# A change to a kernel

A Trainium2 kernel in raw Bass. Each change is traced through the code before it is run; then its result is given, and at the end why.

## The kernel

This version passes the check below. Parts that the changes do not touch are left out, as marked.

~~~python
from contextlib import ExitStack
# ... lines 2 to 7 stand in the diff
ALU = mybir.AluOpType
ACT = mybir.ActivationFunctionType
AX = mybir.AxisListType
P = 128
NB, S, D = 4, 512, 256
H, HD = 16, 16
SC = 64
T = NB * S
NT = T // P
QT = S // P
KD = D // P
NE, FF = 8, 1024
KF = FF // P
HG = 4
NU = H // HG
UNITS = NB * NU
# ... lines 24 to 29 stand in the diff
Q_PART = (0, 0, 1, 1, 0, 2)
K_PART = (0, 1, 0, 1, 2, 0)
ROWS = HD * len(Q_PART)
MROWS = ROWS + 3
# ... lines 34 to 40 stand in the diff
    ctx = ExitStack()
    KB = 1024
    BASE = 16512
    R_CONST = BASE
    R_Q = R_CONST + 11 * KB + 768
    R_K = R_Q + 64 * KB
    R_V = R_K + 64 * KB
    R_O = R_V + 16 * KB
# ... lines 49 to 51 left out
    place = {}
    def sb(name, cols, dt, region, rows=P):
        width = cols * (2 if dt == BF16 else 4)
        at = place.get(region, region)
        place[region] = at + (width + 31) // 32 * 32
        return nc.alloc_sbuf_tensor_at(name, [rows, cols], dt, offset=at)
    def sem(name):
        return ctx.enter_context(nc.semaphore(name))
    def ds(start, n):
        return slice(start, start + n) if isinstance(start, int) else bass.ds(start, n)
# ... lines 62 to 67 stand in the diff
    ltri = sb("ltri", P, BF16, R_CONST)
    onesb = sb("onesb", P, BF16, R_CONST)
# ... lines 70 to 72 left out
    numbers = sb("numbers", NSLOT, F32, R_CONST, 1)
# ... lines 74 to 84 left out
    more = sb("more", NE, F32, R_CONST)
# ... lines 86 to 93 left out
    wide = sb("wide", NSLOT * NE, F32, R_CONST, 1)
    wide2 = sb("wide2", NSLOT * NE, F32, R_CONST, 1)
# ... lines 96 to 109 stand in the diff
    vu = [None, None]
    for i in (1, 0):
        vu[i] = sb(f"vu{i}", QT * H * VW, F32, R_K)
    xTb = [sb(f"xTb{b}", KD * S, F32, R_K) for b in range(NB)]
    assert place[R_K] <= R_K + 32 * KB
    oT = sb("oT", NB * NU * S, F32, R_O)
    probs = [sb(f"probs{i}", S, F32, R_P) for i in range(8)]
    Y_REG = R_K + 48 * KB
# ... lines 118 to 124 stand in the diff
    place[LATE] = LATE
    wo_s = sb("wo_s", wn, F32, LATE)
# ... lines 127 to 139 left out
    place[X_REG] = X_REG
# ... lines 141 to 149 left out
    place[X_REG] = X_REG + 16 * KB
# ... lines 151 to 153 left out
    place[R_P] = R_P
    probs2 = [sb(f"probs2_{i}", S, F32, R_P) for i in range(8)]
    assert place[X_REG] <= LATE
    place[Y_REG] = Y_REG
    osb = [sb(f"osb{i}", D, F32, Y_REG) for i in range(2)]
    o2 = [sb(f"o2_{i}", D, F32, Y_REG) for i in range(2)]
    ybuf = [sb(f"ybuf{i}", D, F32, Y_REG) for i in range(QT)]
    xTs = sb("xTs", KD * S, F32, Y_REG)
    rec = [sb(f"rec{i}", H, F32, Y_REG) for i in range(2)]
    bst = [sb(f"bst{i}", 6, F32, Y_REG) for i in range(QT)]
    mv = sb("mv", 2 * QT, F32, Y_REG)
# ... lines 165 to 171 stand in the diff
    w1c = [sb(f"w1c{i}", KD * FF, F32, R_O) for i in range(2)]
    hidT = [sb(f"hidT{i}", FF, F32, R_O) for i in range(2)]
# ... lines 174 to 176 left out
    mt = sb("mt", 2 * NSLOT, F32, R_O)
# ... lines 178 to 184 left out
    ps = ctx.enter_context(nc.psum_tensor("ps", [P, 8, 512], F32))
# ... lines 186 to 190 left out
    s_w = [sem(f"w{n}_loaded") for n in "qkv"]
    s_pad = sem("pad_ready")
    s_padded = sem("metas_padded")
    s_late = sem("late_weights_loaded")
# ... lines 195 to 243 left out
    s_planned = sem("plan_ready")
    s_we = sem("expert_weights_loaded")
    s_mt = [sem(f"meta_loaded_{n}") for n in range(len(META_GROUPS))]
    s_g = [sem(f"x_gathered_{n}") for n in range(2)]
    s_tpx = sem("tile_x_turned")
# ... lines 249 to 255 stand in the diff
    s_fin = [sem(f"sums_loaded_{b}") for b in range(NB)]
    s_fs = sem("final_stats")
# ... lines 258 to 264 left out
    s_out = sem("output_stored")
    s_xT = [sem(f"xT_loaded_{b}") for b in range(NB)]
# ... lines 267 to 279 stand in the diff
    s_e = sem("scores_ready")
    s_exp = sem("probs_ready")
# ... lines 282 to 290 left out
    def max_slot(w, k):
        turned = w if k >= TURN_AT else max(w - 1, 0)
        return TILES * w + k + turned
# ... lines 294 to 310 stand in the diff
            for r in range(3):
# ... lines 312 to 323 stand in the diff
            sp.dma_start(xTb[b][:, :].rearrange("p (k n) -> p k n", k=KD),
                         xT.rearrange("(k p) n -> p k n", p=P)[:, :, b * S:(b + 1) * S]).then_inc(s_xT[b], 16)
        def load_w(w_s, w, s):
            sp.dma_start(w_s[:, :].rearrange("p (k n) -> p k n", k=KD), w.rearrange("(k p) n -> p k n", p=P)).then_inc(s, 16)
        load_w(wq_s, wqT, s_w[0])
        load_w(wk_s, wkT, s_w[1])
        load_w(wv_s, wvT, s_w[2])
        load_x(1)
        sp.wait_ge(s_pad, 1)
        sp.dma_start(metas.rearrange("(p a) c -> p (a c)", p=P), pad_meta[:, :]).then_inc(s_padded, 16)
        def load_residual(b):
# ... lines 335 to 345 stand in the diff
            for b_s, bias, rows in ((bv_s, xbv, SC), (bo_s, xbo, P)):
# ... lines 347 to 370 stand in the diff
        sp.wait_ge(s_k2st, 16)
        for g, r in enumerate(K_PART):
            sp.dma_start(k2st[HD * g:HD * g + HD, :].rearrange("d (h t) -> d h t", h=H),
                         scrk2[:, r].rearrange("(h d) t -> d h t", d=HD)).then_inc(s_k2, 16)
        for b in range(NB):
# ... lines 376 to 382 left out
            for g, r in enumerate(Q_PART):
                sp.dma_start(qst[HD * g:HD * g + HD, ds(b * H * S, H * S)].rearrange("d (h t) -> d h t", h=H),
# ... lines 385 to 417 stand in the diff
        for b in range(NB):
            sp.dma_start(xr_v[:, QT * b:QT * (b + 1), :], acc_v[:, QT * b:QT * (b + 1), :]).then_inc(s_fin[b], 16)
# ... lines 420 to 423 left out
    @block.gpsimd
    def _(pool):
# ... lines 426 to 435 stand in the diff
        pool.tensor_copy(identb[:, :], identf[:, :]).then_inc(s_ident, 1)
        def copy(to, of):
            v = one[0:of.shape[0], :]
            for _ in of.shape[2:]:
                v = v.unsqueeze(1)
            return pool.tensor_tensor(to, of, v.to_broadcast(list(of.shape)), ALU.mult)
# ... lines 442 to 453 stand in the diff
        def fill(ins):
            filled[0] += 1
# ... lines 456 to 474 left out
        def split_q2(b):
            pool.wait_ge(s_q2c[2], b + 1)
            p_v = parts2[:, :].rearrange("p (m r t) -> p m r t", m=KD, r=3)
            pool.tensor_tensor(p_v[:, :, 2, :], q2t[:, :].rearrange("p (m t) -> p m t", m=KD), p_v[:, :, 1, :],
                               ALU.subtract).then_inc(s_q2c[3], 1)
        pool.wait_ge(s_pv, NB * NU * QT)
# ... lines 481 to 530 left out
        def gather(t):
            for group, (lo, hi) in enumerate(META_GROUPS):
                if t == lo:
                    pool.wait_ge(s_mt[group], 16 * (hi - lo))
# ... lines 535 to 539 left out
        def scatter(t):
# ... lines 541 to 543 left out
            pool.indirect_dma_start(acc, bass.IndirectOffsetOnAxis(slot_meta(t, 0).bitcast(U32), 0),
                                    yw[t % 2][:, :], None, **checked(),
                                    compute_op=ALU.add).then_inc(s_sc, 16)
# ... lines 547 to 555 left out
        for b in range(NB):
            sl = slice(QT * b, QT * (b + 1))
# ... lines 558 to 560 left out
            pool.tensor_tensor(fmr[:, sl], fnm[:, sl], frs[:, sl], ALU.mult).then_inc(s_fm, 1)
    @block.scalar
# ... lines 563 to 596 stand in the diff
        def copy_xT(ph, b, pair):
            act.wait_ge(s_tp3[ph], 2 * b + pair + 1)
            act.activation(xTs[:, :].rearrange("p (k t) -> p k t", k=KD)[:, :, 2 * P * pair:2 * P * (pair + 1)],
                           ps[:, 6, :].rearrange("p (k t) -> p k t", k=KD), ACT.Copy).then_inc(s_xTs[ph], 1)
        q_v = parts2[:, :].rearrange("p (m r t) -> p m r t", m=KD, r=3)
        q2t_v = q2t[:, :].rearrange("p (m t) -> p m t", m=KD)
        def q2_out(b, m):
            act.wait_ge(s_q2, 2 * b + m + 1)
            act.wait_ge(s_q2c[3], b)
            act.activation(q2t[:, m * S:(m + 1) * S], ps[:, 7 - m, :], ACT.Identity, bias=bq4_s[:, m:m + 1],
                           scale=SCALE).then_inc(s_q2t, 1)
        def q2_part1(b):
            act.wait_ge(s_q2t, 2 * b + 2)
            act.wait_ge(s_q2st, 16 * b)
            act.activation(q_v[:, :, 0, :], q2t_v, ACT.Copy).then_inc(s_q2c[0], 1)
        def q2_part2(b):
            act.wait_ge(s_q2c[1], b + 1)
            act.activation(q_v[:, :, 1, :], q2t_v, ACT.Copy).then_inc(s_q2c[2], 1)
# ... lines 615 to 635 left out
        def exps2(b):
            for h in range(H):
                act.wait_ge(s_e2, H * b + h + 1)
                if h % HG == 0 and not (isinstance(b, int) and h < 8):
                    act.wait_ge(s_pv2, NU * b + h // HG - 1)
# ... lines 641 to 666 left out
        def copy_xtT(t, j):
            act.wait_ge(s_tpx, t + 1)
            act.activation(xtT[j % 2][:, :], ps[:, 6, 0:D], ACT.Copy).then_inc(s_xtT, 1)
        def gelu(t, j):
            act.wait_ge(s_mm1, t + 1)
# ... lines 672 to 691 stand in the diff
            if t + 2 < NSLOT:
                copy_xtT(t + 2, t + 2)
        for n in range(NT - QT):
            act.wait_ge(s_fm, n // QT + 1)
            act.activation(xr[:, n * D:(n + 1) * D], xr[:, n * D:(n + 1) * D], ACT.Identity, bias=fmr[:, n:n + 1],
                           scale=frs[:, n:n + 1]).then_inc(s_fn, 1)
    @block.vector
    def _(dve):
        def row_max(w, k):
            n, (qt, i) = max_slot(w, k), divmod(k, HG)
            dve.wait_ge(s_mready, n + 1)
            dve.tensor_reduce(nmx[w % 2][:, QT * i + qt:QT * i + qt + 1], ps[:, n % 3, :], AX.X, ALU.max,
                              negate=True).then_inc(s_mfree, 1)
        def max_T(w):
# ... lines 706 to 713 stand in the diff
                row_max(w, k)
            if w > 0 and k == TURN_AT - 1 and w < UNITS:
# ... lines 716 to 734 stand in the diff
            dve.tensor_tensor(v2all[:, :].rearrange("p (b n) -> p b n", b=NB),
                              bank(0, 2)[0:SC, :].rearrange("p (b n) -> p b n", b=NB),
                              bv_s[:, :].unsqueeze(1).to_broadcast([SC, NB, D]), ALU.add).then_inc(s_v2, 1)
            dve.tensor_scalar(bq4_s[:, :], bq_s[:, :], SCALE, None, ALU.mult).then_inc(s_bq4, 1)
        def context_k():
            dve.wait_ge(s_c, 2)
            for m in range(KD):
                dve.tensor_scalar(k2t[:, m * NB * SC:(m + 1) * NB * SC], ps[:, 2, m * NB * SC:(m + 1) * NB * SC],
                                  bk_s[:, m:m + 1], None, ALU.add).then_inc(s_k2c[0], 1)
# ... lines 744 to 748 left out
            dve.tensor_tensor(k2t_v, k2t_v, k_v[:, :, 0, :], ALU.subtract).then_inc(s_k2c[2], 1)
            dve.wait_ge(s_k2c[2], 1)
            dve.tensor_copy(k_v[:, :, 1, :], k2t_v).then_inc(s_k2c[3], 1)
            dve.wait_ge(s_k2c[3], 1)
            dve.tensor_tensor(k_v[:, :, 2, :], k2t_v, k_v[:, :, 1, :], ALU.subtract).then_inc(s_k2c[4], 1)
# ... lines 754 to 770 stand in the diff
                context_k()
        o_out(UNITS - 1)
        def norm_o(ph, n):
            o_v = ps[:, n % 2, :].rearrange("p (h c) -> p h c", c=VW)
            dve.wait_ge(s_tp1[ph], n + 1)
            dve.reciprocal(rec[n % 2][:, :].unsqueeze(2), o_v[:, :, HD:HD + 1]).then_inc(s_rec[ph], 1)
            dve.wait_ge(s_rec[ph], n + 1)
            dve.tensor_tensor(osb[n % 2][:, :].rearrange("p (h d) -> p h d", d=HD), o_v[:, :, 0:HD],
                              rec[n % 2][:, :].unsqueeze(2).to_broadcast([P, H, HD]), ALU.mult).then_inc(s_on[ph], 1)
        def add_residual(ph, n):
# ... lines 781 to 784 left out
            dve.tensor_tensor(ybuf[t][:, :], ps[:, 4 + n % 2, 0:D], xr[:, n * D:(n + 1) * D], ALU.add).then_inc(s_y[ph], 1)
# ... lines 786 to 789 left out
            if t == QT - 1:
                dve.wait_ge(s_mv[ph], n + 1)
                dve.tensor_scalar(ve[:, :], mv[:, :].rearrange("p (t c) -> p t c", c=2)[:, :, 1], EPS, None,
                                  ALU.add).then_inc(s_ve[ph], 1)
        def normalise(ph, b):
            dve.wait_ge(s_rstd[ph], b + 1)
            for t in range(QT):
                n = QT * b + t
                dve.tensor_scalar(xr[:, n * D:(n + 1) * D], ybuf[t][:, :], mv[:, 2 * t:2 * t + 1], rstd[:, t:t + 1],
                                  ALU.subtract, ALU.mult).then_inc(s_xn[ph], 1)
# ... lines 800 to 841 left out
        def max2_T(b, at=6):
# ... lines 843 to 952 left out
        plan_step(dve.tensor_tensor(wt, numbers[:, :].unsqueeze(2).to_broadcast(tne),
                                    ends[:, :].unsqueeze(1).to_broadcast(tne), ALU.is_ge))
        plan_step(dve.tensor_reduce(planf[0][:, :], wt, AX.X, ALU.add))
        plan_step(dve.tensor_scalar(planf[0][:, :], planf[0][:, :], float(NE - 1), None, ALU.min))
        plan_step(dve.tensor_copy(plan[0][:, :], planf[0][:, :]))
        plan_step(dve.tensor_tensor(wt2, wt, spare[:, :].unsqueeze(1).to_broadcast(tne), ALU.mult))
        plan_step(dve.tensor_reduce(planf[1][:, :], wt2, AX.X, ALU.add))
# ... lines 960 to 980 stand in the diff
            sl = slice(QT * b, QT * (b + 1))
            dve.wait_ge(s_fin[b], 16)
# ... lines 983 to 989 left out
            dve.tensor_scalar(fve[:, sl], var, EPS, None, ALU.add).then_inc(s_fv, 1)
            dve.tensor_scalar(fnm[:, sl], mean, -1.0, None, ALU.mult).then_inc(s_fv, 1)
        dve.wait_ge(s_fm, NB)
        for n in range(NT - QT, NT):
            dve.tensor_scalar(xr[:, n * D:(n + 1) * D], xr[:, n * D:(n + 1) * D], frs[:, n:n + 1], fmr[:, n:n + 1],
                              ALU.mult, ALU.add).then_inc(s_fl, 1)
    @block.tensor
    def _(pe):
# ... lines 998 to 1009 stand in the diff
            pe.matmul(ps[0:TILES, n % 3, 0:P], nmx[w % 2][:, :], identf[:, :], start=True, stop=True).then_inc(s_mready, 1)
        def maxima(t):
            w, k = divmod(t, TILES)
            if w < UNITS:
                max_tile(w, k)
            if w > 0 and k == TURN_AT - 1 and w < UNITS:
# ... lines 1016 to 1059 stand in the diff
            if kt == 0:
                pe.wait_ge(s_oev, u)
            if u % NU == 0 and kt % 2 == 0:
                pe.wait_ge(s_vev, 2 * b + kt // 2 + 1)
            pe.wait_ge(s_exp, HG * (g + 1))
            for i in range(HG):
                at = (kt * H + u % NU * HG + i) * VW
                mm = pe.matmul(ps[VW * i:VW * (i + 1), 7, :], vu[b % 2][:, at:at + VW], probs[g % 2 * HG + i][:, :],
                               start=(kt == 0), stop=(kt == QT - 1))
            mm.then_inc(s_pv, 1)
        def context_v():
            pe.wait_ge(s_late, 16 * LATE_LOADS)
            pe.wait_ge(s_mfree, LAST_SLOT + 1)
            for b in range(NB):
                for k in range(KD):
                    mm = pe.matmul(ps[0:SC, b // 2, (b % 2) * D:(b % 2 + 1) * D],
                                   ctx_s[:, k * NB * SC + b * SC:k * NB * SC + (b + 1) * SC],
                                   xwv_s[:, k * D:(k + 1) * D], start=(k == 0), stop=(k == KD - 1))
            mm.then_inc(s_c, 1)
        def context_k():
            for m in range(KD):
                for k in range(KD):
# ... lines 1082 to 1104 stand in the diff
                context_k()
        pv(UNITS * QT - 1)
        pe.wait_ge(s_oev, UNITS)
        def turn_o(ph, n):
            if n >= 2:
                pe.wait_ge(s_on[ph], n - 1)
            for g in range(NU):
                mm = pe.transpose(ps[:, n % 2, g * P:(g + 1) * P],
                                  oT[:, (n // QT * NU + g) * S + n % QT * P:(n // QT * NU + g) * S + (n % QT + 1) * P],
                                  identf[:, :])
            mm.then_inc(s_tp1[ph], 1)
        def turn_back(ph, n):
# ... lines 1117 to 1119 left out
            for k in range(KD):
                mm = pe.transpose(ps[:, 2 + n % 2, k * P:(k + 1) * P], osb[n % 2][:, k * P:(k + 1) * P], identf[:, :])
            mm.then_inc(s_tp2[ph], 1)
        def out_proj(ph, n):
# ... lines 1124 to 1126 left out
            for k in range(KD):
                mm = pe.matmul(ps[:, 4 + n % 2, 0:D], o2[n % 2][:, k * P:(k + 1) * P],
                               (wo_s, xwo_s)[ph][:, k * D:(k + 1) * D], start=(k == 0), stop=(k == KD - 1))
            mm.then_inc(s_op[ph], 1)
        def turn_x(ph, b, pair):
# ... lines 1132 to 1134 left out
            for i in range(2):
                n = QT * b + 2 * pair + i
                for k in range(KD):
                    mm = pe.transpose(ps[:, 6, k * 2 * P + i * P:k * 2 * P + (i + 1) * P],
# ... lines 1139 to 1150 left out
        def q2_proj(b, m):
            pe.wait_ge(s_xTs[0], 2 * b + 2)
            pe.wait_ge(s_q2t, 2 * b)
            for k in range(KD):
                mm = pe.matmul(ps[:, 7 - m, :], xwq_s[:, k * D + m * P:k * D + (m + 1) * P],
# ... lines 1156 to 1163 left out
        def max2_tile(b, t):
# ... lines 1165 to 1167 left out
            for h in range(H):
                mm = pe.matmul(ps[:, slot + h // 8, (h % 8) * SC:(h % 8 + 1) * SC],
# ... lines 1170 to 1172 left out
        def max2_turn(b, at=6):
            pe.wait_ge(s_m2p, b + 1)
            pe.wait_ge(s_m2c, b)
            for g in range(2):
                mm = pe.transpose(ps[:, at, :].bitcast(BF16)[0:3 * 8 * QT, g * P:(g + 1) * P],
# ... lines 1178 to 1184 left out
        def pv2(b, g):
            pe.wait_ge(s_exp2, H * b + HG * (g + 1))
            pe.wait_ge(s_oev2, NU * b + g + 1)
            for h in range(HG * g, HG * (g + 1)):
                mm = pe.matmul(ps[VW * (h % HG):VW * (h % HG + 1), 7, :], v2u[:, h * VW:(h + 1) * VW],
# ... lines 1190 to 1242 left out
        def logits(b, tiles):
# ... lines 1244 to 1246 left out
            for t in tiles:
                for k in range(KD):
                    mm = pe.matmul(ps[:, 7, t * NE:(t + 1) * NE], xTs[:, k * S + t * P:k * S + (t + 1) * P],
                                   rw_s[:, k * NE:(k + 1) * NE], start=(k == 0), stop=(k == KD - 1))
            if tiles[-1] == QT - 1:
                mm.then_inc(s_lg, 1)
        def positions(b):
            pe.wait_ge(s_rt, RT * b + SEL_STEP)
            at = 64
# ... lines 1256 to 1259 left out
            pe.matmul(ps[:, 7, at:at + QT * NE].rearrange("p (t e) -> p t e", e=NE), onesb[:, :],
                      base[:, :].unsqueeze(1).to_broadcast([P, QT, NE]), start=False, stop=True).then_inc(s_pos, 1)
        pe.wait_ge(s_fill, FILLED)
        pe.wait_ge(s_oev2, NB * NU + 1)
# ... lines 1264 to 1270 left out
        def turn_tile(t, j, turn):
            pe.wait_ge(s_g[j % 2], 16 * (turn + 1))
            if not (isinstance(t, int) and t == 0):
                pe.wait_ge(s_xtT, t)
# ... lines 1275 to 1283 stand in the diff
            for f in range(KF):
                for k in range(KD):
                    mm = pe.matmul(ps[:, 2 * (j % 2) + f // 4, f % 4 * P:(f % 4 + 1) * P],
                                   w1c[j % 2][:, k * FF + f * P:k * FF + (f + 1) * P], xtT[j % 2][:, k * P:(k + 1) * P],
                                   start=(k == 0), stop=(k == KD - 1))
            mm.then_inc(s_mm1, 1)
        def expert_out(t, j):
            e = pe.value_load(plan[0][0:1, ds(t, 1)], min_val=0, max_val=NE - 1)
            pe.wait_ge(s_h, t + 1)
            if not (isinstance(t, int) and t < 2):
# ... lines 1294 to 1311 stand in the diff
        with pe.Fori(1, NSLOT // 4) as i:
            for j in range(4):
                tile(4 * i + j, j, i)
        for t in range(NSLOT // 4 * 4, NSLOT):
            tile(t, t % 4, t // 4)
    ctx.close()
def kernel(x, ctx_1024, L0_attn_w_q, L0_attn_w_k, L0_attn_w_v, L0_attn_w_o, L0_xattn_wq, L0_xattn_bq, L0_xattn_wk,
# ... lines 1319 to 1323 left out
    rows = x.reshape(T, D)
# ... lines 1325 to 1341 left out
~~~

## The check

Each version is built for the chip and then run in the instruction-level simulator with its race detector on. The run must end, and the outputs must be finite and agree with the reference within bounds. A version can fail by a data race, a semaphore race, a deadlock, NaN or inf, wrong values, a read of memory that it has not written, or a refusal by the build. The simulator fills memory that was never written with NaN and refuses most reads of bytes that still belong to an earlier tile. The race detector takes semaphore waits and drains, with what follows from them, as order. Queue order serves between TensorE's matmuls and transposes, except in the row-tile case below; on another engine it does not order a compute instruction's write after an earlier compute instruction's read, whatever the distance. It also counts as data races, when nothing orders them, two engines on one PSUM bank and 32-partition quadrant, reads included; two matmuls from different row tiles of one tiling mode into one bank and quadrant; and two Pool instructions in which different Q7 cores both read or both write the same 16 partitions, the cores being counted from each operand's start partition. A wait on an engine's compute instruction covers its earlier compute instructions. Most reads of SBUF or PSUM bytes last written under another tensor's name are refused, padding included.

## Change 1, to the kernel above

~~~diff
--- before.py
+++ after.py
@@ -2,6 +2,7 @@
 import concourse.bass as bass
 from concourse import mybir
 F32 = mybir.dt.float32
+F32R = mybir.dt.float32r
 BF16 = mybir.dt.bfloat16
 I32 = mybir.dt.int32
 U32 = mybir.dt.uint32
@@ -24,6 +25,9 @@
 TILES = HG * QT
 LEAD = 26
 TURN_AT = 3
+HIGHS = 2 * HD
+MAX_ROWS = 2
+PROJECTIONS = ("q0", "k0", "q1", "k1", "v0", "q2", "k2", "v1", "q3", "k3")
 VW = 32
 SCALE = HD ** -0.5
 EPS = 1e-5
@@ -34,7 +38,7 @@
 CAP = T // P
 NSLOT = (2 * T) // P + NE - 1
 PAD_BLOCK = NE * CAP
-META_GROUPS = ((0, 4), (4, 8), (8, NSLOT))
+META_GROUPS = tuple((t, min(t + 4, NSLOT)) for t in range(0, NSLOT, 4))
 NO_TOKEN = 2 * T
 def decoder_layer(nc, x, xT, ctxT, wqT, wkT, wvT, woT, xwq, xbq, xwk, xbk, xwv, xbv, xwo, xbo,
                   rwT, w1T, w2T, out):
@@ -62,6 +66,7 @@
     identf = sb("identf", P, F32, R_CONST)
     identb = sb("identb", P, BF16, R_CONST)
     onesrc = sb("onesrc", 512, BF16, R_CONST, 3)
+    onesr = sb("onesr", S // HG, F32, R_CONST, HG)
     one = sb("one", 1, F32, R_CONST)
     ahead = sb("ahead", 3, F32, R_CONST)
     halves = sb("halves", NT, F32, R_CONST)
@@ -96,14 +101,15 @@
     planf = [sb(f"planf{i}", NSLOT, F32, R_CONST, 1) for i in range(3)]
     plan = [sb(f"plan{i}", NSLOT, I32, R_CONST, 1) for i in range(2)]
     nmx = [sb(f"nmx{i}", TILES, F32, R_CONST) for i in range(2)]
-    mT = [sb(f"mT{i}", P, F32, R_CONST, TILES) for i in range(2)]
+    mT_hi = [sb(f"mT_hi{i}", P, F32R, R_CONST, TILES) for i in range(2)]
+    mT_lo = [sb(f"mT_lo{i}", P, F32R, R_CONST, TILES) for i in range(2)]
     halfsum = sb("halfsum", 2 * HG, F32, R_CONST)
-    own = sb("own", 2, F32, R_CONST)
-    own_q = sb("own_q", 2, F32, R_CONST)
-    spare_row = sb("spare_row", 2, F32, R_CONST)
+    half = sb("half", 2, F32, R_CONST)
+    sign = sb("sign", 1, F32, R_CONST)
+    not_low = sb("not_low", 1, F32, R_CONST)
+    quarter = sb("quarter", 1, F32, R_CONST)
     assert place[R_CONST] <= R_Q
-    qm = [sb(f"qm{u}", S, F32, R_Q) for u in range(UNITS)]
-    km = [sb(f"km{u}", S, F32, R_Q) for u in range(UNITS)]
+    qa, qb, ka, kb = ([sb(f"{n}{i}", S, F32R, R_Q) for i in range(2 * NU)] for n in ("qa", "qb", "ka", "kb"))
     assert place[R_Q] <= R_K
     place[R_Q] = R_Q
     qst = sb("qst", NB * H * S, BF16, R_Q, MROWS)
@@ -118,7 +124,9 @@
     wq_s = sb("wq_s", KD * D, F32, Y_REG)
     wk_s = sb("wk_s", KD * D, F32, Y_REG)
     wv_s = sb("wv_s", KD * D, F32, Y_REG)
-    wvu = sb("wvu", KD * D, F32, Y_REG)
+    wqd = sb("wqd", KD * NU * P, F32, Y_REG)
+    wkd = sb("wkd", KD * NU * P, F32, Y_REG)
+    assert place[Y_REG] <= R_V
     wn = D * KD
     xr = sb("xr", NT * D, F32, R_V)
     LATE = R_K + 32 * KB
@@ -165,7 +173,7 @@
     ve = sb("ve", QT, F32, Y_REG)
     rstd = sb("rstd", QT, F32, Y_REG)
     assert place[Y_REG] <= R_K + 64 * KB
-    EW = KD * FF + KF * D
+    EW = KF * D
     place[R_Q] = R_Q
     wexp = sb("wexp", NE * EW, F32, R_Q)
     place[R_O] = R_O
@@ -249,7 +257,7 @@
     s_xtT = sem("tile_x_copied")
     s_mm1 = sem("hidden_ready")
     s_h = sem("gelu_ready")
-    s_w1c = [sem(f"w1_copied_{k}") for k in range(KD)]
+    s_w1c = [sem(f"w1_loaded_{k}") for k in range(2)]
     s_mm2 = sem("expert_out_ready")
     s_yw = sem("weighted_out_ready")
     s_sc = sem("outputs_added")
@@ -267,13 +275,18 @@
     s_ident = sem("ident_ready")
     s_const = sem("const_ready")
     s_half = sem("half_sums_ready")
-    s_own = sem("row_masks_ready")
-    s_wvu = sem("wv_columns_by_unit")
+    s_sign = sem("row_signs_ready")
+    s_wd0 = sem("first_unit_columns_doubled")
+    s_wd = sem("other_columns_doubled")
     s_vones = sem("v_ones_set")
     s_proj = sem("proj_ready")
-    s_qev = sem("q_unit_ready")
-    s_kev = sem("k_unit_ready")
+    s_qb = sem("q_high_ready")
+    s_ka = sem("k_high_ready")
+    s_qa = sem("q_both_ready")
+    s_kb = sem("k_low_ready")
+    s_one = sem("ones_rows_loaded")
     s_vev = sem("v_half_ready")
+    s_mhi = sem("max_high_ready")
     s_mready = sem("max_scores_ready")
     s_mfree = sem("max_scores_used")
     s_mrow = [sem("max_rows_even_loaded"), sem("max_rows_odd_loaded")]
@@ -294,17 +307,23 @@
     def turn_slot(w):
         return TILES * (w + 1) + w + (TURN_AT if w + 1 < UNITS else 0)
     LAST_SLOT = turn_slot(UNITS - 1)
-    def max_row(j):
-        return HD if j == 0 else 0
-    def proj_bank(b, n):
-        return (6, 3, 4, 5, 7, 6)[n] if b == 0 else 6
-    LATE_LOADS = 2 * HG + 6 + 4
+    FIRST_BANKS = {"q0": 6, "k0": 3, "q1": 4, "k1": 5, "v0": 7, "q2": 3, "k2": 4, "v1": 6, "q3": 6, "k3": 6}
+    def proj_bank(b, name):
+        return FIRST_BANKS[name] if b == 0 else 6
+    def proj_number(b, name):
+        return len(PROJECTIONS) * b + PROJECTIONS.index(name)
+    LATE_LOADS = 1 + 6 + 4
     CONTEXT_V, CONTEXT_K = UNITS * TILES - 14, UNITS * TILES - 6
-    PROLOGUE = {1: 2, 3: 3, 6: 4, 9: 5}
-    PROJECTED_AT = {3 + 8 * n: n for n in range(6)}
-    def projection_at(e):
-        b, at = e // (NU * TILES) + 1, e % (NU * TILES) - 4
-        return (b, PROJECTED_AT[at]) if b < NB and at in PROJECTED_AT else None
+    PROLOGUE = {1: "q1", 4: "k1", 8: "v0", 12: "q2", 16: "k2"}
+    FIRST_BATCH_AT = {2: "v1", 6: "q3", 11: "k3"}
+    NEXT_BATCH_AT = {3: "q0", 9: "k0", 17: "q1", 23: "k1", 29: "v0", 35: "q2", 41: "k2", 47: "v1", 53: "q3", 59: "k3"}
+    def projections_at(e):
+        b, at = divmod(e, NU * TILES)
+        if b == 0 and at in FIRST_BATCH_AT:
+            return ((0, FIRST_BATCH_AT[at]),)
+        if b + 1 < NB and at in NEXT_BATCH_AT:
+            return ((b + 1, NEXT_BATCH_AT[at]),)
+        return ()
     def max2_rows(queue, b):
         queue.wait_ge(s_m2c, b + 1)
         for hh in range(2):
@@ -312,12 +331,6 @@
                 queue.dma_start(qst[ROWS + r:ROWS + r + 1, ds(b * H * S + hh * H * S // 2, H * S // 2)]
                              .rearrange("p (a t) -> p a t", t=P),
                              mT2[8 * QT * r:8 * QT * (r + 1), hh * P:(hh + 1) * P]).then_inc(s_m2l, 16)
-    def copy_w1(engine, copy, t, j, k):
-        e = engine.value_load(plan[0][0:1, ds(t, 1)], min_val=0, max_val=NE - 1)
-        engine.wait_ge(s_we, 32 * (e + 1))
-        if not (isinstance(t, int) and t < 2):
-            engine.wait_ge(s_mm1, t - 1)
-        copy(w1c[j % 2][:, k * FF:(k + 1) * FF], wexp[:, ds(e * EW + k * FF, FF)]).then_inc(s_w1c[k], 1)
     @block.sync
     def _(sp):
         def load_x(b):
@@ -335,11 +348,6 @@
             sl = slice(QT * b, QT * (b + 1))
             sp.dma_start(xr[:, :].rearrange("p (n d) -> p n d", d=D)[:, sl, :],
                          x.rearrange("(n p) d -> p n d", p=P)[:, sl, :]).then_inc(s_xr[b], 16)
-        def load_wo(j):
-            for i in range(HG):
-                at = 2 * HD * i + HD * j
-                sp.dma_start(wo_s[HG * HD * j + HD * i:HG * HD * j + HD * (i + 1), :].rearrange("d (k n) -> d k n", k=KD),
-                             woT.rearrange("(k r) n -> r k n", r=P)[at:at + HD, :, :]).then_inc(s_late, 16)
         def load_biases():
             for b_s, bias in ((bq_s, xbq), (bk_s, xbk)):
                 sp.dma_start(b_s[:, :], bias[:, :]).then_inc(s_late, 16)
@@ -347,24 +355,33 @@
                 sp.dma_start(b_s[:, :], bias.unsqueeze(0).to_broadcast([rows, D])).then_inc(s_late, 16)
         def load_ones():
             sp.wait_ge(s_const, 1)
-            sp.wait_ge(s_vev, 2 * NB)
+            sp.wait_ge(s_proj, len(PROJECTIONS) * NB)
             sp.dma_start(k2st[ROWS:MROWS, :].rearrange("p (a b) -> p a b", b=512),
                          onesrc[:, :].unsqueeze(1).to_broadcast([3, H * NB * SC // 512, 512])).then_inc(s_k2, 16)
+        def ones_rows(u):
+            sp.wait_ge(s_kb, u + 1)
+            for r in range(HD, HD + MAX_ROWS):
+                sp.dma_start(kb[u % (2 * NU)][r:P:HIGHS, :].bitcast(F32).rearrange("p (a t) -> p a t", a=HG),
+                             onesr[:, :].unsqueeze(1).to_broadcast([HG, HG, S // HG])).then_inc(s_one, 16)
         def max_rows(w):
             sp.wait_ge(s_mfree, turn_slot(w) + 1)
-            r = max_row(w % 2)
-            for i in range(HG):
-                sp.dma_start(qm[w][2 * HD * i + r:2 * HD * i + r + 1, :].rearrange("p (a t) -> p a t", t=P),
-                             mT[w % 2][QT * i:QT * (i + 1), :]).then_inc(s_mrow[w % 2], 16)
-        BEHIND_ROWS = {0: lambda: load_x(2), 1: lambda: load_x(3), 2: lambda: load_wo(0), 3: lambda: load_wo(1),
+            for r, m in ((HD, mT_hi), (HD + 1, mT_lo)):
+                for i in range(HG):
+                    sp.dma_start(qb[w % (2 * NU)][HIGHS * i + r:HIGHS * i + r + 1, :].bitcast(F32).rearrange("p (a t) -> p a t", t=P),
+                                 m[w % 2][QT * i:QT * (i + 1), :].bitcast(F32)).then_inc(s_mrow[w % 2], 16)
+        BEHIND_ROWS = {0: lambda: load_x(2), 1: lambda: load_x(3), 2: lambda: load_w(wo_s, woT, s_late),
                        4: lambda: load_w(xwk_s, xwk, s_late), 5: lambda: load_w(xwv_s, xwv, s_late),
                        6: lambda: load_w(ctx_s, ctxT, s_late), 7: lambda: load_w(xwq_s, xwq, s_late),
                        8: lambda: load_w(xwo_s, xwo, s_late), 9: lambda: load_w(rw_s, rwT, s_late), 10: load_biases,
                        11: lambda: load_residual(0), 12: lambda: load_residual(1), 13: lambda: load_residual(2),
                        14: lambda: load_residual(3), 15: load_ones}
+        ones_rows(0)
         for w in range(UNITS):
+            if w + 1 < UNITS:
+                ones_rows(w + 1)
             max_rows(w)
-            BEHIND_ROWS[w]()
+            if w in BEHIND_ROWS:
+                BEHIND_ROWS[w]()
         sp.wait_ge(s_k2c[4], 1)
         sp.dma_start(scrk2.rearrange("(m p) r t -> p m (r t)", p=P),
                      k2parts[:, :].rearrange("p (m a) -> p m a", m=KD)).then_inc(s_k2st, 16)
@@ -385,33 +402,42 @@
                              scr2[ds(b, 1), :, r].rearrange("b (h d) t -> d (b h) t", d=HD)).then_inc(s_q2l, 16)
         def load_expert(e):
             if e > 0:
-                sp.wait_ge(s_we, 32 * e)
-            sp.dma_start(wexp[:, ds(e * EW, KD * FF)].rearrange("p (k f) -> p k f", k=KD),
-                         w1T[ds(e, 1)].rearrange("e (k p) f -> p (e k) f", p=P)).then_inc(s_we, 16)
-            sp.dma_start(wexp[:, ds(e * EW + KD * FF, KF * D)].rearrange("p (k n) -> p k n", k=KF),
+                sp.wait_ge(s_we, 16 * e)
+            sp.dma_start(wexp[:, ds(e * EW, KF * D)].rearrange("p (k n) -> p k n", k=KF),
                          w2T[ds(e, 1)].rearrange("e (k p) n -> p (e k) n", p=P)).then_inc(s_we, 16)
         for b in range(NB - 1):
             max2_rows(sp, b + 1)
             sp.wait_ge(s_pv2, QT * (b + 1))
             load_expert(b)
         sp.wait_ge(s_pv2, QT * NB)
-        for e in range(NB - 1, NE - 2):
+        for e in range(NB - 1, NE):
             load_expert(e)
         sp.wait_ge(s_pos, NB)
         sp.wait_ge(s_x2[0], 16 * NB)
         sp.wait_ge(s_x2[1], 16 * NB)
-        load_expert(NE - 2)
+        def load_w1(t, j):
+            e = sp.value_load(plan[0][0:1, ds(t, 1)], min_val=0, max_val=NE - 1)
+            if not (isinstance(t, int) and t < 2):
+                sp.wait_ge(s_mm1, t - 1)
+            sp.dma_start(w1c[j % 2][:, :].rearrange("p (k f) -> p k f", k=KD),
+                         w1T[ds(e, 1)].rearrange("e (k p) f -> p (e k) f", p=P)).then_inc(s_w1c[j % 2], 16)
         sp.wait_ge(s_planned, 1)
+        load_w1(0, 0)
         for i in range(2):
             sp.wait_ge(s_disp[i], 16 * NT)
         def load_meta(t, group):
             row = sp.value_load(plan[1][0:1, ds(t, 1)], min_val=0, max_val=PAD_BLOCK * P)
             sp.dma_start(mt[:, 2 * t:2 * t + 2], metas[ds(row, P), :]).then_inc(s_mt[group], 16)
-        for group, (lo, hi) in enumerate(META_GROUPS):
-            for t in range(lo, hi):
+        def load_metas(group):
+            for t in range(*META_GROUPS[group]):
                 load_meta(t, group)
-            if group == 0:
-                load_expert(NE - 1)
+        load_metas(0)
+        load_w1(1, 1)
+        load_metas(1)
+        for t in range(2, NSLOT):
+            load_w1(t, t)
+            if t % 4 == 2 and t // 4 + 2 < len(META_GROUPS):
+                load_metas(t // 4 + 2)
         sp.wait_ge(s_sc, 16 * NSLOT)
         acc_v, out_v = (a.rearrange("(n p) d -> p n d", p=P) for a in (acc, out))
         xr_v = xr[:, :].rearrange("p (n d) -> p n d", d=D)
@@ -426,10 +452,12 @@
         pool.memset(identf[:, :], 0.0).then_inc(s_ident, 1)
         pool.memset(onesrc[:, :], 1.0).then_inc(s_const, 1)
         pool.memset(one[:, :], 1.0).then_inc(s_const, 1)
+        pool.memset(quarter[:, :], SCALE).then_inc(s_const, 1)
+        pool.memset(onesr[:, :], 1.0).then_inc(s_const, 1)
         pool.memset(ahead[:, 1:2], 0.0).then_inc(s_oev2, 1)
         pool.memset(ahead[:, 2:3], 0.0).then_inc(s_const, 1)
         pool.wait_ge(s_ident, 1)
-        pool.wait_ge(s_const, 2)
+        pool.wait_ge(s_const, 4)
         pool.affine_select(out=identf[:, :], in_=identf[:, :], compare_op=ALU.not_equal, fill=1.0, base=0,
                            pattern=[[-1, P]], channel_multiplier=1).then_inc(s_ident, 1)
         pool.wait_ge(s_ident, 2)
@@ -442,12 +470,13 @@
         pad_v = pad_meta[:, :].rearrange("p (a c) -> p a c", c=2)
         pool.memset(pad_v[:, :, 1], 0.0)
         pool.memset(pad_v[:, :, 0].bitcast(I32), NO_TOKEN).then_inc(s_pad, 1)
-        pool.wait_ge(s_w[2], 16)
-        for k in range(KD):
-            for m in range(KD):
-                at = k * D + m * P
-                copy(wvu[:, at:at + P].rearrange("p (j i d) -> p j i d", j=2, d=HD),
-                     wv_s[:, at:at + P].rearrange("p (i j d) -> p j i d", j=2, d=HD)).then_inc(s_wvu, 1)
+        for n, (w_s, wd) in enumerate(((wq_s, wqd), (wk_s, wkd))):
+            pool.wait_ge(s_w[n], 16)
+            for k in range(KD):
+                v = w_s[:, k * D + HG * HD:(k + 1) * D].rearrange("p (h d) -> p h d", d=HD).unsqueeze(2).to_broadcast([P, H - HG, 2, HD])
+                pool.tensor_tensor(wd[:, k * NU * P + P:(k + 1) * NU * P].rearrange("p (h r d) -> p h r d", r=2, d=HD), v,
+                                   (quarter, one)[n][:, :].unsqueeze(1).unsqueeze(1).to_broadcast([P, H - HG, 2, HD]),
+                                   ALU.mult).then_inc(s_wd, 1)
         for i in range(2):
             pool.memset(vu[i][:, :], 1.0).then_inc(s_vones, 1)
         filled = [0]
@@ -563,34 +592,34 @@
     def _(act):
         act.dma_start(xTb[0][:, :].rearrange("p (k n) -> p k n", k=KD),
                       xT.rearrange("(k p) n -> p k n", p=P)[:, :, 0:S]).then_inc(s_xT[0], 16)
-        def q_units(b, m):
-            act.wait_ge(s_proj, 6 * b + 2 * m + 1)
-            for j in range(2):
-                act.activation(qm[NU * b + 2 * m + j][:, :], ps[:, proj_bank(b, 2 * m), :], ACT.Identity,
-                               scale=own_q[:, j:j + 1]).then_inc(s_qev, 1)
-        def v_units(b, half):
-            act.wait_ge(s_proj, 6 * b + 4 + half + 1)
+        def q_high(b, u, name):
+            act.wait_ge(s_proj, proj_number(b, name) + 1)
+            act.activation(qb[(NU * b + u) % (2 * NU)][:, :], ps[:, proj_bank(b, name), :], ACT.Copy).then_inc(s_qb, 1)
+        def k_high(b, u, name):
+            act.wait_ge(s_proj, proj_number(b, name) + 1)
+            act.activation(ka[(NU * b + u) % (2 * NU)][:, :], ps[:, proj_bank(b, name), :], ACT.Identity,
+                           scale=sign[:, 0:1]).then_inc(s_ka, 1)
+        def v_units(b, half, name):
+            act.wait_ge(s_proj, proj_number(b, name) + 1)
+            if b == 0 and half == 0:
+                act.wait_ge(s_vones, 2)
             if half == 0 and b >= 2:
                 act.wait_ge(s_pv, NU * QT * (b - 1))
             act.activation(vu[b % 2][:, :].rearrange("p (t h c) -> p t h c", t=QT, c=VW)[:, 2 * half:2 * half + 2, :, 0:HD],
-                           ps[:, proj_bank(b, 4 + half), :].rearrange("p (t h d) -> p t h d", t=2, d=HD),
+                           ps[:, proj_bank(b, name), :].rearrange("p (t h d) -> p t h d", t=2, d=HD),
                            ACT.Copy).then_inc(s_vev, 1)
-        def evict(b, n):
-            if n in (0, 2):
-                q_units(b, n // 2)
-            if n >= 4:
-                v_units(b, n - 4)
-        act.wait_ge(s_own, 3)
-        act.wait_ge(s_vones, 2)
-        for n in range(6):
-            evict(0, n)
+        def evict(b, name):
+            {"q": q_high, "k": k_high, "v": v_units}[name[0]](b, int(name[1]), name)
+        act.wait_ge(s_sign, 2)
+        for name in ("q0", "k0", *PROLOGUE.values()):
+            evict(0, name)
         for e in range(UNITS * TILES):
             act.wait_ge(s_e, e + 1)
             if e % HG == 0 and e >= 8:
                 act.wait_ge(s_pv, e // HG - 1)
             act.activation(probs[e % 8][:, :], ps[:, 3 + e % 3, :], ACT.Exp).then_inc(s_exp, 1)
-            if projection_at(e):
-                evict(*projection_at(e))
+            for b, name in projections_at(e):
+                evict(b, name)
         def copy_o2(ph, n):
             act.wait_ge(s_tp2[ph], n + 1)
             act.activation(o2[n % 2][:, :], ps[:, 2 + n % 2, 0:D], ACT.Copy).then_inc(s_o2[ph], 1)
@@ -672,20 +701,13 @@
             if not (isinstance(t, int) and t < 2):
                 act.wait_ge(s_mm2, t - 1)
             act.activation(hidT[j % 2][:, :], bank(2 * (j % 2), 2), ACT.Gelu).then_inc(s_h, 1)
-        def w1_half(t, j):
-            copy_w1(act, lambda to, of: act.activation(to, of, ACT.Copy), t, j, 1)
-        act.wait_ge(s_planned, 1)
-        w1_half(0, 0)
-        w1_half(1, 1)
         copy_xtT(0, 0)
         gelu(0, 0)
         copy_xtT(1, 1)
-        w1_half(2, 2)
         with act.Fori(0, NSLOT // 4) as i:
             for j in range(4):
                 gelu(4 * i + j + 1, j + 1)
                 copy_xtT(4 * i + j + 2, j + 2)
-                w1_half(4 * i + j + 3, j + 3)
         for t in range(NSLOT // 4 * 4, NSLOT):
             if t + 1 < NSLOT:
                 gelu(t + 1, t + 1)
@@ -706,8 +728,10 @@
             n = turn_slot(w)
             dve.wait_ge(s_mready, n + 1)
             if w >= 2:
-                dve.wait_ge(s_mrow[w % 2], 16 * HG * (w // 2))
-            dve.tensor_copy(mT[w % 2][:, :], ps[0:TILES, n % 3, 0:P]).then_inc(s_mfree, 1)
+                dve.wait_ge(s_mrow[w % 2], 16 * HG * MAX_ROWS * (w // 2))
+            dve.tensor_copy(mT_hi[w % 2][:, :], ps[0:TILES, n % 3, 0:P]).then_inc(s_mhi, 1)
+            dve.wait_ge(s_mhi, w + 1)
+            dve.tensor_tensor(mT_lo[w % 2][:, :], ps[0:TILES, n % 3, 0:P], mT_hi[w % 2][:, :], ALU.subtract).then_inc(s_mfree, 1)
         def maxima(t):
             w, k = divmod(t, TILES)
             if w < UNITS:
@@ -716,19 +740,33 @@
                 max_T(w - 1)
             if t == UNITS * TILES - 1:
                 max_T(w)
-        def k_units(b, m):
-            dve.wait_ge(s_proj, 6 * b + 2 * m + 2)
-            for j in range(2):
-                dve.tensor_scalar(km[NU * b + 2 * m + j][:, :], ps[:, proj_bank(b, 2 * m + 1), :], own[:, j:j + 1],
-                                  spare_row[:, 1 - j:2 - j], ALU.mult, ALU.add).then_inc(s_kev, 1)
-        dve.wait_ge(s_ident, 2)
-        dve.tensor_reduce(halfsum[:, :], identf[:, :].rearrange("p (a d) -> p a d", d=HD), AX.X, ALU.add).then_inc(s_half, 1)
-        dve.tensor_reduce(spare_row[:, :], identf[:, :].rearrange("p (i j d) -> p j i d", j=2, d=HD)[:, :, :, 0], AX.X,
-                          ALU.add).then_inc(s_own, 1)
-        dve.wait_ge(s_half, 1)
-        dve.tensor_reduce(own[:, :], halfsum[:, :].rearrange("p (i j) -> p j i", j=2), AX.X, ALU.add).then_inc(s_own, 1)
-        dve.wait_ge(s_own, 2)
-        dve.tensor_scalar(own_q[:, :], own[:, :], SCALE, None, ALU.mult).then_inc(s_own, 1)
+        def q_both(b, u, name):
+            n = NU * b + u
+            dve.wait_ge(s_qb, n + 1)
+            dve.scalar_tensor_tensor(out=qa[n % (2 * NU)][:, :], in0=ps[:, proj_bank(b, name), :], scalar=not_low[:, 0:1],
+                                     in1=qb[n % (2 * NU)][:, :], op0=ALU.mult, op1=ALU.add).then_inc(s_qa, 1)
+        def k_low(b, u, name):
+            n = NU * b + u
+            dve.wait_ge(s_ka, n + 1)
+            dve.tensor_tensor(kb[n % (2 * NU)][:, :], ps[:, proj_bank(b, name), :], ka[n % (2 * NU)][:, :],
+                              ALU.subtract).then_inc(s_kb, 1)
+        def evict(b, name):
+            if name[0] in "qk":
+                {"q": q_both, "k": k_low}[name[0]](b, int(name[1]), name)
+        for n, (w_s, wd) in enumerate(((wq_s, wqd), (wk_s, wkd))):
+            dve.wait_ge(s_w[n], 16)
+            for k in range(KD):
+                v = w_s[:, k * D:k * D + HG * HD].rearrange("p (h d) -> p h d", d=HD).unsqueeze(2).to_broadcast([P, HG, 2, HD])
+                dve.tensor_scalar(wd[:, k * NU * P:k * NU * P + P].rearrange("p (h r d) -> p h r d", r=2, d=HD), v,
+                                  (SCALE, 1.0)[n], None, ALU.mult).then_inc(s_wd0, 1)
+            if n == 0:
+                dve.wait_ge(s_ident, 2)
+                dve.tensor_reduce(halfsum[:, :], identf[:, :].rearrange("p (a d) -> p a d", d=HD), AX.X, ALU.add).then_inc(s_half, 1)
+                dve.wait_ge(s_half, 1)
+                dve.tensor_reduce(half[:, :], halfsum[:, :].rearrange("p (i j) -> p j i", j=2), AX.X, ALU.add).then_inc(s_half, 1)
+                dve.wait_ge(s_half, 2)
+                dve.tensor_tensor(sign[:, :], half[:, 0:1], half[:, 1:2], ALU.subtract).then_inc(s_sign, 1)
+                dve.tensor_scalar(not_low[:, :], half[:, 1:2], -1.0, None, ALU.mult).then_inc(s_sign, 1)
         def context_v():
             dve.wait_ge(s_c, 1)
             dve.wait_ge(s_late, 16 * LATE_LOADS)
@@ -754,17 +792,19 @@
         def o_out(u):
             dve.wait_ge(s_pv, QT * (u + 1))
             dve.tensor_copy(oT[:, u * S:(u + 1) * S], ps[:, 7, :]).then_inc(s_oev, 1)
-        k_units(0, 0)
+        dve.wait_ge(s_sign, 2)
+        evict(0, "q0")
+        evict(0, "k0")
         for t in range(LEAD):
             maxima(t)
-            if t == 3:
-                k_units(0, 1)
+            if t in PROLOGUE:
+                evict(0, PROLOGUE[t])
         for e in range(UNITS * TILES):
             maxima(e + LEAD)
             if e % TILES == 1 and e >= TILES:
                 o_out(e // TILES - 1)
-            if projection_at(e) and projection_at(e)[1] in (1, 3):
-                k_units(projection_at(e)[0], projection_at(e)[1] // 2)
+            for b, name in projections_at(e):
+                evict(b, name)
             if e == CONTEXT_V:
                 context_v()
             if e == CONTEXT_K:
@@ -960,21 +1000,15 @@
         plan_step(dve.tensor_tensor(planf[1][:, :], planf[1][:, :], numbers[:, :], ALU.add))
         plan_step(dve.tensor_scalar(planf[2][:, :], planf[1][:, :], float(PAD_BLOCK), float(P), ALU.min, ALU.mult))
         dve.tensor_copy(plan[1][:, :], planf[2][:, :]).then_inc(s_planned, 1)
-        def w1_half(t, j):
-            copy_w1(dve, dve.tensor_copy, t, j, 0)
         def weigh(t):
             dve.wait_ge(s_mm2, t + 1)
             if t >= 2:
                 dve.wait_ge(s_sc, 16 * (t - 1))
             dve.tensor_scalar(yw[t % 2][:, :], ps[:, 4 + t % 2, 0:D], slot_meta(t, 1), None, ALU.mult).then_inc(s_yw, 1)
         dve.wait_ge(s_planned, 1)
-        w1_half(0, 0)
-        w1_half(1, 1)
         for group, (lo, hi) in enumerate(META_GROUPS):
             dve.wait_ge(s_mt[group], 16 * (hi - lo))
             for t in range(lo, hi):
-                if t + 2 < NSLOT:
-                    w1_half(t + 2, t)
                 weigh(t)
         for b in range(NB):
             tiles = range(QT * b, QT * (b + 1))
@@ -998,12 +1032,14 @@
         def max_tile(w, k):
             n, (qt, i) = max_slot(w, k), divmod(k, HG)
             if k == 0:
-                pe.wait_ge(s_qev, w + 1)
-                pe.wait_ge(s_kev, w + 1)
+                pe.wait_ge(s_qa, w + 1)
+                pe.wait_ge(s_kb, w + 1)
             if n >= 3:
                 pe.wait_ge(s_mfree, n - 2)
-            rows = slice(2 * HD * i, 2 * HD * (i + 1))
-            pe.matmul(ps[:, n % 3, :], qm[w][rows, qt * P:(qt + 1) * P], km[w][rows, :], start=True, stop=True).then_inc(s_mready, 1)
+            u, both, highs = w % (2 * NU), slice(HIGHS * i, HIGHS * (i + 1)), slice(HIGHS * i, HIGHS * i + HD)
+            pe.matmul(ps[:, n % 3, :], qa[u][both, qt * P:(qt + 1) * P], ka[u][both, :], start=True, stop=False)
+            pe.matmul(ps[:, n % 3, :], qb[u][highs, qt * P:(qt + 1) * P], kb[u][highs, :], start=False,
+                      stop=True).then_inc(s_mready, 1)
         def max_turn(w):
             n = turn_slot(w)
             pe.wait_ge(s_mfree, max(max_slot(w, TILES - 1) + 1, n - 2))
@@ -1016,44 +1052,41 @@
                 max_turn(w - 1)
             if t == UNITS * TILES - 1:
                 max_turn(w)
-        def project(b, n):
-            at = proj_bank(b, n)
+        def project(b, name):
+            at, n, i = proj_bank(b, name), PROJECTIONS.index(name), int(name[1])
             if n == 0:
                 pe.wait_ge(s_xT[b], 16)
-                if b > 0:
-                    pe.wait_ge(s_vev, 2 * b)
-            elif b > 0 and n in (1, 3):
-                pe.wait_ge(s_qev, NU * b + n + 1)
-            elif b > 0 and n in (2, 4):
-                pe.wait_ge(s_kev, NU * b + n)
-            elif b > 0 and n == 5:
-                pe.wait_ge(s_vev, 2 * b + 1)
-            elif n == 5:
-                pe.wait_ge(s_qev, 2)
-            if n < 4:
-                w_s, m = (wq_s, wk_s)[n % 2], n // 2
-                if b == 0 and m == 0:
-                    pe.wait_ge(s_w[n % 2], 16)
+            if b > 0 or name in ("q2", "k2", "v1", "q3", "k3"):
+                before = {"q2": "k0", "k2": "q1", "v1": "q0"}.get(name) if b == 0 else None
+                before = before or PROJECTIONS[n - 1]
+                s, per = {"q": (s_qa, NU), "k": (s_kb, NU), "v": (s_vev, 2)}[before[0]]
+                pe.wait_ge(s, per * (b if n > 0 else b - 1) + int(before[1]) + 1)
+            if name[0] in "qk":
+                wd = (wqd, wkd)[name[0] == "k"]
+                if b == 0:
+                    pe.wait_ge(*((s_wd0, 2 * KD if name == "k0" else KD) if i == 0 else (s_wd, 2 * KD)))
                 for k in range(KD):
-                    mm = pe.matmul(ps[:, at, :], w_s[:, k * D + m * P:k * D + (m + 1) * P],
+                    mm = pe.matmul(ps[:, at, :], wd[:, (k * NU + i) * P:(k * NU + i + 1) * P],
                                    xTb[b][:, k * S:(k + 1) * S], start=(k == 0), stop=(k == KD - 1))
             else:
-                if b == 0 and n == 4:
-                    pe.wait_ge(s_wvu, KD * KD)
-                for i in range(2):
-                    t = 2 * (n - 4) + i
+                if b == 0:
+                    pe.wait_ge(s_w[2], 16)
+                for t in range(2):
                     for k in range(KD):
-                        mm = pe.matmul(ps[:, at, i * D:(i + 1) * D], xTb[b][:, k * S + t * P:k * S + (t + 1) * P],
-                                       wvu[:, k * D:(k + 1) * D], start=(k == 0), stop=(k == KD - 1))
+                        mm = pe.matmul(ps[:, at, t * D:(t + 1) * D], xTb[b][:, k * S + (2 * i + t) * P:k * S + (2 * i + t + 1) * P],
+                                       wv_s[:, k * D:(k + 1) * D], start=(k == 0), stop=(k == KD - 1))
             mm.then_inc(s_proj, 1)
         def exp_tile(e):
             u, (kt, i) = e // TILES, divmod(e % TILES, HG)
             if e % TILES == 0:
-                pe.wait_ge(s_mrow[u % 2], 16 * HG * (u // 2 + 1))
+                pe.wait_ge(s_mrow[u % 2], 16 * HG * MAX_ROWS * (u // 2 + 1))
+                pe.wait_ge(s_one, 16 * MAX_ROWS * (u + 1))
             if e >= 3:
                 pe.wait_ge(s_exp, e - 2)
-            rows = slice(2 * HD * i, 2 * HD * (i + 1))
-            pe.matmul(ps[:, 3 + e % 3, :], km[u][rows, kt * P:(kt + 1) * P], qm[u][rows, :], start=True, stop=True).then_inc(s_e, 1)
+            w, both, more = u % (2 * NU), slice(HIGHS * i, HIGHS * (i + 1)), slice(HIGHS * i, HIGHS * i + HD + MAX_ROWS)
+            pe.matmul(ps[:, 3 + e % 3, :], ka[w][both, kt * P:(kt + 1) * P], qa[w][both, :], start=True, stop=False)
+            pe.matmul(ps[:, 3 + e % 3, :], kb[w][more, kt * P:(kt + 1) * P], qb[w][more, :], start=False,
+                      stop=True).then_inc(s_e, 1)
         def pv(g):
             u, kt = divmod(g, QT)
             b = u // NU
@@ -1082,23 +1115,23 @@
                     mm = pe.matmul(ps[:, 2, m * NB * SC:(m + 1) * NB * SC], xwk_s[:, k * D + m * P:k * D + (m + 1) * P],
                                    ctx_s[:, k * NB * SC:(k + 1) * NB * SC], start=(k == 0), stop=(k == KD - 1))
             mm.then_inc(s_c, 1)
-        project(0, 0)
-        project(0, 1)
+        project(0, "q0")
+        project(0, "k0")
         pe.wait_ge(s_ident, 3)
         for t in range(LEAD):
             maxima(t)
             if t in PROLOGUE:
                 project(0, PROLOGUE[t])
-        pe.wait_ge(s_qev, NU)
-        pe.wait_ge(s_kev, NU)
-        pe.wait_ge(s_vev, 2)
+        pe.wait_ge(s_qa, 3)
+        pe.wait_ge(s_kb, 3)
+        pe.wait_ge(s_vev, 1)
         for e in range(UNITS * TILES):
             exp_tile(e)
             maxima(e + LEAD)
             if e % HG == 1 and e >= HG:
                 pv(e // HG - 1)
-            if projection_at(e):
-                project(*projection_at(e))
+            for b, name in projections_at(e):
+                project(b, name)
             if e == CONTEXT_V:
                 context_v()
             if e == CONTEXT_K:
@@ -1275,9 +1308,8 @@
             for k in range(KD):
                 mm = pe.transpose(ps[:, 6, k * P:(k + 1) * P], xt[j % 2][:, k * P:(k + 1) * P], identf[:, :])
             mm.then_inc(s_tpx, 1)
-        def hidden(t, j):
-            for k in range(KD):
-                pe.wait_ge(s_w1c[k], t + 1)
+        def hidden(t, j, turn):
+            pe.wait_ge(s_w1c[j % 2], 16 * (turn + 1))
             pe.wait_ge(s_xtT, t + 1)
             if not (isinstance(t, int) and t < 2):
                 pe.wait_ge(s_h, t - 1)
@@ -1294,18 +1326,19 @@
                 pe.wait_ge(s_yw, t - 1)
             for f in range(KF):
                 mm = pe.matmul(ps[:, 4 + j % 2, 0:D], hidT[j % 2][:, f * P:(f + 1) * P],
-                               wexp[:, ds(e * EW + KD * FF + f * D, D)], start=(f == 0), stop=(f == KF - 1))
+                               wexp[:, ds(e * EW + f * D, D)], start=(f == 0), stop=(f == KF - 1))
             mm.then_inc(s_mm2, 1)
         def tile(t, j, i):
             last = isinstance(t, int)
             if not (last and t + 1 >= NSLOT):
-                hidden(t + 1, j + 1)
+                hidden(t + 1, j + 1, 2 * i + (j + 1) // 2)
             if not (last and t + 2 >= NSLOT):
                 turn_tile(t + 2, j, 2 * i + j // 2 + 1)
             expert_out(t, j)
         pe.wait_ge(s_planned, 1)
+        pe.wait_ge(s_we, 16 * NE)
         turn_tile(0, 0, 0)
-        hidden(0, 0)
+        hidden(0, 0, 0)
         turn_tile(1, 1, 0)
         for j in range(4):
             tile(j, j, 0)
~~~

### Trace

1. The hunks in order.
   - Names: adds `F32R`, `HIGHS`=32, `MAX_ROWS`=2 and ten `PROJECTIONS`. `META_GROUPS` becomes groups of four slots (NSLOT=39, so ten groups).
   - SBUF: adds `onesr`, `mT_hi`/`mT_lo`, `half`, `sign`, `not_low` and `quarter`. The `qa, qb, ka, kb` rings of 8 replace `qm`/`km`. `wqd`/`wkd` replace `wvu`. `EW` shrinks to `KF * D`.
   - Semaphores: `s_w1c` per slot parity, and `s_sign`, `s_wd0`, `s_wd`, `s_qb`, `s_ka`, `s_qa`, `s_kb`, `s_one`, `s_mhi`.
   - Schedule: new tables and PSUM banks; `copy_w1` is removed.
   - SP: `ones_rows`, two-row `max_rows`, `load_w1`, regrouped metas and a single `load_w(wo_s…)`.
   - Pool: doubled columns. ACT: `q_high`/`k_high`/`v_units`. DVE: `q_both`/`k_low`, split max.
   - PE: two-matmul scores, new project waits, per-parity `s_w1c`.

2. Space. Y_REG holds `wq_s, wk_s, wv_s` at 2 KiB each and `wqd, wkd` at 4 KiB each, 14 KiB, within the 16 KiB up to R_V. R_Q holds 4*8*2 KiB = 64 KiB exactly. `wexp` is 8*2048*4 = 64 KiB. R_CONST grows by 512+1024+32 = 1568 bytes; its earlier total rests on omitted lines.

3. Arithmetic of the split. With `half[:,1]`=1 on low rows, `not_low` is -1 there, so `qa` low rows are hi - q = -lo, and high rows are hi. `ka` takes `sign`: hi on high rows, -hi on low rows. The first matmul gives hi·hi + lo·hi. `kb` high rows hold k - hi, and the second matmul adds hi·lo. Rows 16 and 17 of `kb` must be ones against the max rows of `qb`. Heads are now in natural order, so plain `wv_s` and the plain `wo_s` load agree. `half`, `sign` and `not_low` are each behind `s_half` or `s_sign` waits. This closes.

4. Projection banks. `q2` goes to bank 3 after `k0` (`s_kb` 1). `k2` goes to bank 4 after `q1` (`s_qa` 2). `v1` goes to bank 6 after `q0`, `q3` after `v1`, `k3` after `q3`. Do ACT and DVE ever read one bank together? `q_both` waits `s_qb` and `k_low` waits `s_ka`, so ACT has finished first. Exponent tiles use banks 3 to 5 only after `s_qa` 3 and `s_kb` 3. `v0` in bank 7 is covered by `s_vev` 1. These waits close the bank question.

5. Ring reuse. Unit n=8 writes `ka[0]` after its projection at e=64+9. PE issued all of unit 0's score tiles earlier, and `s_proj` covers them. `max_rows` writes to `qb[0]` and the ones written to `kb[0]` were awaited by `exp_tile(0)`. `max_tile` reads rows 0 to 15 only, while DMA writes rows 16 and 17. The reuse is ordered, provided the DMA waits mean what they say.

6. Could SP stall? The order is `ones_rows(0)`, `ones_rows(1)` (needs `k1`, prologue t=4), `max_rows(0)`. At w=3, `ones_rows(4)` needs batch 1 `k0` at e=9, inside unit 0, which needs `max_rows(0)` only. At w=4, `ones_rows(5)` needs e=23, inside unit 1. At w=7, `ones_rows(8)` needs e=73, inside unit 4. Each wanted projection lies behind max rows already issued. No cycle.

7. Expert weights. `load_w1(t)` waits `s_mm1` t-1, so hidden tile t-2 has consumed the same buffer and the same parity semaphore. `hidden(t+1, j+1, 2i+(j+1)//2)` at j=3 gives turn 2i+2 for t=4i+4, matching 16*(turn+1). Metas: group 2 is issued after `load_w1(2)`, group 9 after t=30, each ahead of the slot that needs it. The two `s_w1c` semaphores have one load in flight each. Closed.

8. Max rows. `s_mrow[w % 2]` gets 2*HG*16 = 128 per unit. `max_rows(w+2)` follows `max_T(w+2)`, which waits 128*((w+2)//2), that is, all of unit w's loads. The parity split keeps one unit's loads in flight per semaphore. `s_late` is waited only at its full total, 1+6+4 loads. Both hold.

9. `s_one` is a further DMA semaphore. `ones_rows(u)` does `sp.wait_ge(s_kb, u + 1)` and two DMAs, each `.then_inc(s_one, 16)`, so 32 per unit. PE waits `pe.wait_ge(s_one, 16 * MAX_ROWS * (u + 1))`: 32 for unit 0, 64 for unit 1, 512 for unit 15. Does anything hold unit 1's DMAs until unit 0's have landed?

10. SP runs `ones_rows(0)`, then at w=0 `ones_rows(1)`, whose only wait is `s_kb` ≥ 2. That is `k_low` of unit 1, which DVE does at t=4 of the prologue; its inputs are `s_proj` and `s_ka`. Nothing on that path waits `s_one`. So four DMAs can be in flight, 64 increments in all, and by count alone PE's wait for 32 can be met by 16 from unit 0's first DMA plus 16 from unit 1's.

11. Does queue order help? The Trainium skill's DMA page states that completion is not FIFO per issuing engine, and that two in-flight DMAs sharing a semaphore let the later one's early engine completions fill the earlier one's count; it asks for one semaphore per in-flight slot. The same SP queue therefore does not order these increments.

12. A middle trip: unit 2's pair waits `max_rows(0)` and `s_kb` 3. Neither depends on `s_one`, so the increments of up to three pairs can be unordered when PE waits 32. At later units, `ones_rows(u+1)` needs `max_rows(u-1)` and a `k_low` projected units earlier, which leaves the same overlap. Only the last wait, 512, is a full total. The fault is independent of timing, since the ordering is missing from the code.

13. The detector meets the ambiguous wait itself at `exp_tile(0)`. Legality of fp32r operands and partition-strided DMA: the DMA's partition step sits in dim 0, as the skill allows, and the fp32r views are bitcast to F32. No refusal is visible in the printed lines.

14. Forecast: the arithmetic, banks and queues hold together; the shared `s_one`, with several units' DMAs in flight and intermediate thresholds, is expected to be reported first as a semaphore race at unit 0's wait.

Verdict before the run: it fails with a semaphore race (chance of passing: 14 in 100).

### Result

The version failed with a semaphore race.

~~~text
SemaphoreRace: PE (I-5012) waits for semaphore $233 ones_rows_loaded >= 32, which can be met by SP (I-248) (incremented it to 16), SP (I-249) (incremented it to 32) and also by SP (I-264) (incremented it to 80), SP (I-265) (incremented it to 96): on hardware the wait may pass after either.
~~~

## Trying a fix

Steps 9 to 12 found this fault. I-248 and I-249 are `ones_rows(0)`, raising `s_one` to 16 and 32. I-264 and I-265, to 80 and 96, are the pair of `ones_rows(2)`, step 12's case. Each pair has to wait for the earlier pairs' full count.

~~~diff
--- before.py
+++ after.py
@@ -360,4 +360,6 @@
                          onesrc[:, :].unsqueeze(1).to_broadcast([3, H * NB * SC // 512, 512])).then_inc(s_k2, 16)
         def ones_rows(u):
+            if u > 0:
+                sp.wait_ge(s_one, 16 * MAX_ROWS * u)
             sp.wait_ge(s_kb, u + 1)
             for r in range(HD, HD + MAX_ROWS):
~~~

SP issues unit u's pair only after all 32u earlier increments, so every later increment is ordered after those that PE's wait counts. The new waits need only DMAs already issued, so they add no cycle, and they take no semaphore or space. What remains is a second fault the first one hid: values with fp32r, left-out region reuse, or the reshaped expert loads. Chance of passing: 80 in 100.

The patched version deadlocked.

~~~text
DeadlockException: Deadlock detected!
simulate(): machine quiescent with 47 timeline(s) still parked — deadlock:
  core 0 I-1760: parked on SemWait { wait: SyncWait { sync_type: semaphore, id: 242, ant_name: Some("pv_done"), wait_mode: sem_ge_imm, wait_value: Some(64), wait_reg: None }, receive_overhead_ns: 8 }
  core 0 I-2266: parked on SemWait { wait: SyncWait { sync_type: semaphore, id: 228, ant_name: Some("proj_ready"), wait_mode: sem_ge_imm, wait_value: Some(11), wait_reg: None }, receive_overhead_ns: 8 }
  core 0 I-2268: parked on DeviceAcquire { device: Engine { engine: Activation, component: WAIT_STAGE }, role: OTHER, parts: DeviceParts { mask: 65535, mode: 0 } }
  core 0 I-2270: parked on DeviceAcquire { device: Engine { engine: Activation, component: WAIT_STAGE }, role: OTHER, parts: DeviceParts { mask: 65535, mode: 0 } }
[cut]
~~~

### A second try, on top of the first

The first fault is gone; this one was hidden behind it. ACT waits for `proj_ready` >= 11, its wait for batch 1's `q0` (`proj_number` 10, plus 1). `NEXT_BATCH_AT` puts that projection at e=3, while `FIRST_BATCH_AT` puts `q3` at 6 and `k3` at 11. In `project(1, "q0")` PE takes `k3` as the one before and waits `s_kb` >= 4, but PE itself issues `k3` only at e=11: it blocks itself. The counts also assume the order of `PROJECTIONS`. Pool's wait for 64 `pv_done` follows; the rest is cut. A repair has to put every batch 1 projection after e=11, `k0` before unit 4's first max tile at e=38 and `k1` before unit 5's at e=54. The table is the place, since dropping the wait would free bank 6 too early.

~~~diff
--- before.py
+++ after.py
@@ -317,5 +317,5 @@
     PROLOGUE = {1: "q1", 4: "k1", 8: "v0", 12: "q2", 16: "k2"}
     FIRST_BATCH_AT = {2: "v1", 6: "q3", 11: "k3"}
-    NEXT_BATCH_AT = {3: "q0", 9: "k0", 17: "q1", 23: "k1", 29: "v0", 35: "q2", 41: "k2", 47: "v1", 53: "q3", 59: "k3"}
+    NEXT_BATCH_AT = {15: "q0", 20: "k0", 25: "q1", 30: "k1", 35: "v0", 40: "q2", 45: "k2", 50: "v1", 55: "q3", 60: "k3"}
     def projections_at(e):
         b, at = divmod(e, NU * TILES)
~~~

Issue order now equals `PROJECTIONS` order, so `s_proj`, `s_qa`, `s_kb` and `s_vev` count as assumed. `k0` at 20 precedes 38, `k1` at 30 precedes 54, and `k3` at 60 ends within the batch; `v0` at 35 follows the old batch's last `pv`. All three engines read the same table. The remaining risk lies in phases not yet reached, such as expert loads and numeric bounds. Chance of passing: 77 in 100.

The patched version passed the check.

The run confirms that both faults are gone in the simulator; the patched version was not run on a chip, and no run tested the new table without the `s_one` wait. Together the patches cure both. "Each pair has to wait for the earlier pairs' full count" is too strong: separate semaphores, reused only after PE's wait, would also do. The first try's list of what might remain did not name the deadlock. The second try's "A repair has to put every batch 1 projection after e=11" holds only while `k3` stays at e=11: issuing `v1`, `q3` and `k3` of batch 0 before batch 1's `q0`, in `PROJECTIONS` order, would also keep PE from blocking itself there, so `NEXT_BATCH_AT` is not the only place. No run tested that. SP gives up overlapping the pairs, and later batches, which had no order fault, move too.

## Why change 1 failed

By the Trainium skill's DMA page, two in-flight DMAs on one semaphore can satisfy an earlier threshold before the first has landed. An increment that a wait does not count is safe if ordered after the wait or after the increments it counts. Before the change no such DMA existed: `k_units` wrote the ones through `spare_row`, and `s_kev` covered them.

The second rule is that an engine must not wait for a result that depends on an instruction it issues only after that wait. The old `PROLOGUE` issued batch 0's projections before the first exponent tile.

By the skill two in-flight DMAs on one semaphore can fill each other's count on a chip too, though this was not run on one.

The trace in hindsight. The forecast was right for the first message, and by the real cause. Steps 9 to 12 decided it. Step 10 built its case on unit 1; the message names increments to 80 and 96, which is the "three pairs" of step 12. Step 6 is false where it finds no cycle: it follows SP and takes batch 1's projections as reached, but PE waits at e=3 for batch 0's `k3`, which it issues at e=11. The second run shows that deadlock, and step 14's claim that the queues hold together falls with it. The constants region's earlier total in step 2 rested on omitted lines. The patched version, which keeps those parts, settles for the check the doubts over space, banks and fp32r legality. For the chip they are not run.

To carry over. When DMAs for successive units share a semaphore and the reader waits for a running total, check that a later unit's DMA is ordered after the reader's earlier wait or after the increments it counts; the same issuing queue gives no such order. When a schedule is split into tables, merge them and check that no engine waits for work it issues later.
